# A change to a kernel

A Trainium2 kernel in raw Bass. Each change is traced through the code before it is run; then its result is given, and at the end why.

## The inputs

From the reference program:

~~~python
kernel_name = 'mk_decoder_preln_d1_seqx_r8_1fa57f'
~~~

The reference program's inputs, by name, type and shape:

~~~text
x: float32 [8, 128, 512]
ctx_4096: float32 [8, 128, 512]
mask_BxSxS2_bk0: bool [8, 128, 128]
L0_attn_freqs_cos: float32 [1, 64]
L0_attn_freqs_sin: float32 [1, 64]
L0_attn_wq: float32 [4096, 512]
L0_attn_wk: float32 [1024, 512]
L0_attn_wv: float32 [1024, 512]
L0_attn_wo: float32 [512, 4096]
L0_attn_k_cache: float32 [128, 32, 8, 128]
L0_attn_v_cache: float32 [128, 32, 8, 128]
L0_attn_block_idx: int32 [16]
L0_xattn_position_bias: float32 [32, 128, 128]
L0_xattn_ln_weight: float32 [512]
L0_xattn_w_q: float32 [4096, 512]
L0_xattn_w_k: float32 [4096, 512]
L0_xattn_w_v: float32 [4096, 512]
L0_xattn_w_out: float32 [512, 4096]
L0_ffn_W1: float32 [512, 2048]
L0_ffn_b1: float32 [2048]
L0_ffn_W2: float32 [2048, 512]
L0_ffn_b2: float32 [512]
~~~

## The kernel

This version passes the check below. Parts that the changes do not touch are left out, as marked.

~~~python
from contextlib import ExitStack
import concourse.bass as bass
from concourse import mybir
F32 = mybir.dt.float32
F32R = mybir.dt.float32r
U8 = mybir.dt.uint8
I32 = mybir.dt.int32
ALU = mybir.AluOpType
ACT = mybir.ActivationFunctionType
AX_X = mybir.AxisListType.X
P = 128
B, D = 8, 512
C = D // P
TOK = B * P
HALF = TOK // 2
NH, NKV = 32, 8
REP = NH // NKV
TOPK, BLOCK, NBLK = 16, 32, 128
T = TOPK * BLOCK + P
KT = T // P
KB = T // BLOCK
# ... lines 22 to 24 left out
UNITS = 2 * NH
# ... lines 26 to 29 left out
def decoder_layer(nc, x, ctxT, mask, fcos, fsin, wq, wk, wv, wo, kc, vc, bidx,
                  xbias, lnw, xwq, xwk, xwv, xwo, w1, b1, w2, b2, out):
    with ExitStack() as ctx:
        def sb(stack, name, shape, dt=F32):
            return stack.enter_context(nc.sbuf_tensor(name, shape, dt))
        def pair(stack, name, shape):
            return sb(stack, name + "_hi", shape, F32R), sb(stack, name + "_lo", shape, F32R)
        def sem(name):
# ... lines 38 to 81 stand in the diff
            xwk_raw = sb(ph, "xwk_raw", [P, 2, C, P])
            xwk_hi, xwk_lo = pair(ph, "xwk", [P, 2, C, P])
            xwq_raw = sb(ph, "xwq_raw", [P, 2, C, P])
# ... lines 85 to 91 stand in the diff
            anykey = sb(ph, "anykey", [P, B])
            sb(ph, "shift3", [P, 8])
# ... lines 94 to 100 stand in the diff
                xprob = sb(lo_, "xprob", [P, 2, 4, P])
                xscore = sb(lo_, "xscore", [P, 2, 4, P])
# ... lines 103 to 108 stand in the diff
            w1_hi, w1_lo = pair(ph, "w1", [P, 2, C, P])
            w2_raw = sb(ph, "w2_raw", [P, 2, D])
            w2_hi, w2_lo = pair(ph, "w2", [P, 2, D])
# ... lines 112 to 122 left out
        bank = ctx.enter_context(nc.psum_tensor("bank", [P, 8, 512], F32))
# ... lines 124 to 129 left out
        L = {}
# ... lines 131 to 133 left out
        s_rope = sem("rope_made")
        s_x0T, s_kvmm, s_knew, s_ktr, s_kvev = (sem(n) for n in (
            "x0_transposed", "kv_product", "knew_roped", "knew_transposed", "kv_evacuated"))
        s_wqraw = [sem(f"wqraw_in{i}") for i in range(2)]
        s_woraw = [sem(f"woraw_in{i}") for i in range(2)]
        s_factor, s_xnv = sem("factors_made"), sem("scaled_by_vector")
# ... lines 140 to 147 stand in the diff
        s_xraw = {n: [sem(f"x{n}raw_in{i}") for i in range(2)] for n in ("q", "k", "o", "bias")}
        s_xvraw = sem("xvraw_in")
        c = {n: sem("c_" + n) for n in (
            "qwhi", "qwlo", "kwhi", "kwlo", "vwhi", "vwlo", "owhi", "owlo", "comb", "S", "score", "max", "exp",
            "tr", "pThi", "pTlo", "pv", "ohi", "osum", "oThi", "oTlo", "q", "qhi", "qlo", "k", "khi", "klo", "v", "vhi", "vlo",
            "rinv", "wo", "y", "res")}
        s_w1raw = [sem(f"w1raw_in{i}") for i in range(2)]
        s_w2raw = [sem(f"w2raw_in{i}") for i in range(2)]
        s_b = sem("b2_in")
        s_b1 = sem("b1_in")
        f = {n: sem("f_" + n) for n in (
# ... lines 159 to 165 stand in the diff
        XT_bank, XQ_bank, XK_bank, XV_bank = (bank[:, i, :] for i in (2, 4, 5, 6))
        XO_last = bank[:, 3, :]
        XW_last = [bank[:, i, :] for i in (7, 5, 6, 4)]
        XW_bank = [bank[:, i, :] for i in (7, 7, 7, 4)]
        H_bank = [bank[:, 4 + i, :] for i in range(2)]
        Y_bank = [[bank[:, i, :] for i in banks] for banks in ((6, 7, 0, 1), (2, 3, 6, 7))]
        LN3_bank = (4, 5, 6, 7, 2, 3, 2, 3)
        def unit_of(n):
# ... lines 174 to 184 stand in the diff
            sp.dma_start(rope[:, 0, 0:64], fcos.partition_broadcast(P)).then_inc(s_rope_in, 16)
            sp.dma_start(rope[:, 1, 0:64], fsin.partition_broadcast(P)).then_inc(s_rope_in, 16)
            sp.dma_start(idx_sb[:, :], bidx).then_inc(s_idx_in, 16)
            for b in range(4):
                sp.dma_start(xacc[:, b, :], x[b]).then_inc(s_x[b], 16)
            sp.dma_start(wq_raw[:, 0], wq[0]).then_inc(s_wqraw[0], 16)
# ... lines 191 to 197 left out
            for t in range(TOPK):
# ... lines 199 to 204 left out
                if t == 3:
                    sp.dma_start(wq_raw[:, 1], wq[1]).then_inc(s_wqraw[1], 16)
# ... lines 207 to 209 left out
                             vc[bass.ds(blk, 1)].rearrange("a t n -> (a t) n")).then_inc(s_vcache, 16)
            for h in range(2):
# ... lines 212 to 217 stand in the diff
                h, hp = it * 4 + u // 2, (u // 2) % 2
                if not isinstance(h, int) or h + 3 < NH:
                    sp.wait_ge(a["rot"], h + 2)
                    sp.dma_start(wq_raw[:, (hp + 1) % 2],
                                 wq[bass.ds(h + 3, 1)].rearrange("a p c n -> (a p) c n"))\
                      .then_inc(s_wqraw[(hp + 1) % 2], 16)
                if not isinstance(h, int) or h + 2 < NH:
                    sp.wait_ge(a["wohi"], h + 1)
# ... lines 226 to 247 stand in the diff
            for h in range(2):
                sp.dma_start(bias_sb[:, h], xbias[h]).then_inc(s_xraw["bias"][h], 16)
            sp.dma_start(xwk_raw[:, 1], xwk[1]).then_inc(s_xraw["k"][1], 16)
            sp.dma_start(xwq_raw[:, 1], xwq[1]).then_inc(s_xraw["q"][1], 16)
            sp.wait_ge(a["wo"], LAST1)
# ... lines 253 to 308 left out
        def _(pool):
# ... lines 310 to 318 left out
            def rotate(h, hp, loads):
                pool.wait_ge(s_wqraw[hp], loads)
                if h is not None:
                    pool.wait_ge(a["wqhi"], h)
                    pool.wait_ge(a["wqlo"], h)
# ... lines 324 to 339 stand in the diff
            def split_lo(dst, raw, hi, hi_sem, h, lo_sem):
                pool.wait_ge(hi_sem, h + 1)
# ... lines 342 to 365 stand in the diff
            pool.wait_ge(s_mask, 16)
            g.tensor_scalar(negmask[:, :, :], mask_sb[:, :, :], -NEG, NEG, ALU.mult, ALU.add).then_inc(s_neg, 1)
            def bias_mask(n, slot, half, hp, loads):
                pool.wait_ge(s_xraw["bias"][hp], loads)
                g.tensor_tensor(comb[:, slot], bias_sb[:, hp].unsqueeze(1).to_broadcast([P, 4, P]),
# ... lines 371 to 376 stand in the diff
            def c_step(it, u):
                n = it * 4 + u
                h, hp = it * 2 + u // 2, (u // 2) % 2
                static = isinstance(h, int)
                if not static or n + 2 < UNITS:
                    pool.wait_ge(c["score"], n + 1)
                    h2, half2 = unit_of(n + 2) if static else (h + 1, u % 2)
                    loads = (h2 // 2 + 1 if static else it + (u // 2 + 1) // 2 + 1) * 16
# ... lines 385 to 417 left out
        def _(act):
            s = nc.scalar
            def copy(dst, src):
                return s.activation(dst, src, ACT.Copy)
# ... lines 422 to 430 left out
            def ln_scale(half, tiles):
                act.wait_ge(s_factor, half + 1)
                for b in tiles:
                    s.activation(xn2[:, b, :], xacc[:, b, :], ACT.Identity, bias=nrm[:, 4, b:b + 1],
                                 scale=nrm[:, 6, b:b + 1]).then_inc(L[2, "xn"], 1)
            def second_hi(half, chunks):
                for ch in chunks:
                    act.wait_ge(L[2, "tr"], 4 * half + ch + 1)
                    s.activation(xT_hi[:, ch, half * HALF:(half + 1) * HALF], LN2_bank[half][ch], ACT.Copy,
                                 scale=lnw_sb[:, ch:ch + 1]).then_inc(L[2, "hi"], 1)
# ... lines 441 to 453 left out
            def wq_split(h, hp):
                act.wait_ge(a["rot"], h + 1)
                copy(wq_hi[:, hp], wq_rot[:, :, :]).then_inc(a["wqhi"], 1)
            def raw_split(hi, raw, in_sem, loads, out_sem):
                act.wait_ge(in_sem, loads)
                copy(hi, raw).then_inc(out_sem, 1)
            def k_group(grp, slot):
                copy(K_hi[:, slot].rearrange("p (b t) -> p b t", t=BLOCK), K_all[:, :, grp, :]).then_inc(a["Khi"], 1)
# ... lines 462 to 472 stand in the diff
            first_sqrt(1, slice(0, 1))
            first_sqrt(2, slice(1, 4))
            act.wait_ge(L[1, "tr"], 1)
            copy(x0T[:, :, :], bank[:, ln_bank(1, 0), :].rearrange("p (c n) -> p c n", c=C)).then_inc(s_x0T, 1)
# ... lines 477 to 492 left out
            for i in range(2, 4):
                exps(0, 0, i)
            kv_evac(1)
            act.wait_ge(s_kvev, 4)
# ... lines 497 to 546 stand in the diff
            def xq_evac(n, k, cnt):
                act.wait_ge(c["q"], cnt)
                copy(xq_hi[:, k], XQ_bank).then_inc(c["qhi"], 1)
            def c_exps(n, slot):
                for i in range(4):
                    act.wait_ge(c["max"], n + 1)
                    s.activation(xprob[:, slot, i, :], xscore[:, slot, i, :], ACT.Exp,
                                 bias=negmax[:, slot, i:i + 1], scale=1.0,
                                 accum_out=rowsum[:, slot, i:i + 1]).then_inc(c["exp"], 1)
            def residual(tiles):
                for b in tiles:
                    act.wait_ge(L[2, "xn"], b + 1)
                    s.activation(xacc[:, b, :], xacc[:, b, :], ACT.Identity, bias=nrm[:, 9, b:b + 1],
                                 scale=nrm[:, 8, b:b + 1]).then_inc(c["res"], 1)
            def v_evac(half, j, cnt, src=XV_bank):
# ... lines 562 to 573 stand in the diff
            ln_sqrt(2, 3)
            v_evac(1, 0, 3, V_first[2])
# ... lines 576 to 586 left out
            def c_step(it, u):
# ... lines 588 to 590 left out
                more1, more2 = (not static or n + 1 < UNITS), (not static or n + 2 < UNITS)
# ... lines 592 to 626 left out
            def prob_hi(n):
                act.wait_ge(c["tr"], n + 1)
                copy(xpT[:, :, 0, :], XT_bank.rearrange("p (t n) -> p t n", t=4)).then_inc(c["pThi"], 1)
            def out_hi(n):
                act.wait_ge(c["pv"], n + 1)
                copy(xoT_hi[:, n % 2], XO_last).then_inc(c["oThi"], 1)
# ... lines 633 to 676 left out
        def _(dve):
# ... lines 678 to 732 left out
            def k_rope(m):
                dve.wait_ge(s_kvmm, m + 1)
                src = bank[:, 4 + m % 2, :].rearrange("p (g e n) -> p g e n", g=4, e=2)
# ... lines 736 to 739 left out
                for e in range(2):
                    cos = rope[:, 0, e * 64:(e + 1) * 64].unsqueeze(1).to_broadcast([P, 4, 64])
# ... lines 742 to 748 left out
                v.tensor_tensor(q_lo[:, k], M_bank, q_hi[:, k], ALU.subtract).then_inc(a["qlo"], 1)
            def k_group(grp, slot, cnt):
                dve.wait_ge(a["Khi"], cnt)
                v.tensor_tensor(K_lo[:, slot].rearrange("p (b t) -> p b t", t=BLOCK), K_all[:, :, grp, :],
                                K_hi[:, slot].rearrange("p (b t) -> p b t", t=BLOCK),
                                ALU.subtract).then_inc(a["Klo"], 1)
            def v_group(grp, slot, cnt):
                dve.wait_ge(a["Vhi"], cnt)
                v.tensor_tensor(V_lo[:, slot], V_all[:, :, bass.ds(grp * P, P)] if not isinstance(grp, int)
                                else V_all[:, :, grp * P:(grp + 1) * P],
                                V_hi[:, slot], ALU.subtract).then_inc(a["Vlo"], 1)
            def maxes(n, slot, i):
# ... lines 761 to 769 stand in the diff
                                       xacc[:, 4 * half + i, :], ALU.mult, ALU.add).then_inc(sems["y"], 1)
# ... lines 771 to 786 left out
            k_group(0, 0, 1)
# ... lines 788 to 832 stand in the diff
            ln_stats(0)
# ... lines 834 to 840 stand in the diff
                                xV_hi[:, half, 2 * j:2 * j + 2, :], ALU.subtract).then_inc(c["vlo"], 1)
            def xq_lo_evac(k, cnt):
                dve.wait_ge(c["qhi"], cnt)
                v.tensor_tensor(xq_lo[:, k], XQ_bank, xq_hi[:, k], ALU.subtract).then_inc(c["qlo"], 1)
# ... lines 845 to 860 left out
            def second_outer(half):
# ... lines 862 to 867 left out
                v.scalar_tensor_tensor(nrm[:, 4, sl], meanvar[:, sl, 0], -1.0, nrm[:, 6, sl],
                                       ALU.mult, ALU.mult).then_inc(s_factor, 1)
            def second_lo(half):
                for ch in range(C):
                    dve.wait_ge(L[2, "hi"], 4 * half + ch + 1)
                    cols = slice(half * HALF, (half + 1) * HALF)
# ... lines 874 to 884 stand in the diff
            xk_lo_evac(0, 1)
# ... lines 886 to 888 left out
            v_evac(1, 0, 3, V_first[2])
# ... lines 890 to 944 left out
                    v.tensor_tensor(xq_lo[:, k], XQ_bank, xq_hi[:, k], ALU.subtract).then_inc(c["qlo"], 1)
# ... lines 946 to 980 left out
                v.tensor_tensor(xoT_lo[:, n % 2], XO_last, xoT_hi[:, n % 2], ALU.subtract).then_inc(c["oTlo"], 1)
# ... lines 982 to 1059 left out
        def _(pe):
            t = nc.tensor
            def mm3(dst, w, m, start, stop):
                t.matmul(dst, w[0], m[0], start=start, stop=False)
                t.matmul(dst, w[0], m[1], start=False, stop=False)
                return t.matmul(dst, w[1], m[0], start=False, stop=stop)
# ... lines 1066 to 1098 left out
            def k_transpose(m):
                pe.wait_ge(s_knew, m + 1)
                if m:
                    pe.wait_ge(s_kvev, 3)
# ... lines 1103 to 1117 stand in the diff
                if m == 3:
                    pe.wait_ge(s_kvev, 1)
                pe.wait_ge(s_kvraw[m], 16)
                for ch in range(C):
                    last = t.matmul(bank[:, KV_BANK[m], :], x0T[:, ch, :], kv_raw[:, m, ch, :],
# ... lines 1123 to 1150 left out
            for i in range(2, 4):
                pe.wait_ge(a["exp"], i - 1)
                scores(0, 0, 0, i)
            k_transpose(1)
            def a_out(m, hp, i, M):
# ... lines 1156 to 1225 stand in the diff
                    pe.wait_ge(c["vlo"], cnt)
                for tt in range(2):
                    tok = (4 * half + 2 * j + tt) * P
                    for ch in range(C):
                        last = mm3(dst[:, tt * 2 * P:(tt + 1) * 2 * P], [z[:, ch, tok:tok + P] for z in cT],
                                   [z[:, ch, :] for z in (xwv_hi, xwv_lo)], ch == 0, ch == C - 1)
                last.then_inc(c["v"], 1)
# ... lines 1233 to 1248 left out
            def c_scores(n, k):
                pe.wait_ge(c["qlo"], n + 1)
                pe.wait_ge(c["klo"], n + 1)
                for i in range(4):
                    cols = slice(i * P, (i + 1) * P)
# ... lines 1254 to 1268 stand in the diff
            first_queries(0)
# ... lines 1270 to 1272 left out
            pe.wait_ge(c["vlo"], 3)
# ... lines 1274 to 1467 left out
~~~

## The check

Each version is built for the chip and then run in the instruction-level simulator with its race detector on. The run must end, and the outputs must be finite and agree with the reference within bounds. A version can fail by a data race, a semaphore race, a deadlock, NaN or inf, wrong values, a read of memory that it has not written, or a refusal by the build. The simulator fills memory that was never written with NaN and refuses most reads of bytes that still belong to an earlier tile.

## Change 1, to the kernel above

~~~diff
--- before.py
+++ after.py
@@ -38,44 +38,47 @@
             return ctx.enter_context(nc.semaphore(name))
         xacc = sb(ctx, "xacc", [P, B, D])
         xT_hi, xT_lo = pair(ctx, "xT", [P, C, TOK])
+        WX = 2 * C * P
+        wx_raw = sb(ctx, "wx_raw", [P, WX])
+        wx_hi = sb(ctx, "wx_hi", [P, WX + 128], F32R)
+        wx_lo = sb(ctx, "wx_lo", [P, WX + 128], F32R)
         ident = sb(ctx, "ident", [P, P])
         stats = sb(ctx, "stats", [P, B, 6])
         meanvar = sb(ctx, "meanvar", [P, B, 2])
         nrm = sb(ctx, "nrm", [P, 10, B])
         negmax = sb(ctx, "negmax", [P, 2, 4])
-        rowsum = sb(ctx, "rowsum", [P, 2, 4])
-        rinv = sb(ctx, "rinv", [P, 2, 4])
-        sb(ctx, "shift2", [P, 8])
+        rowsum = sb(ctx, "rowsum", [P, 4, 4])
+        rinv = sb(ctx, "rinv", [P, 4, 4])
+        idx_sb = sb(ctx, "idx_sb", [1, TOPK], I32)
+        sb(ctx, "shift2", [P, 40])
+        wq_raw, wq_hi, wq_lo = (z[:, 0:WX].rearrange("p (a c n) -> p a c n", a=2, c=C)
+                                for z in (wx_raw, wx_hi, wx_lo))
+        xwv_raw = wx_raw[:, :].rearrange("p (c n) -> p c n", c=C)
+        xwv_hi, xwv_lo = (z[:, 64:64 + WX].rearrange("p (c n) -> p c n", c=C) for z in (wx_hi, wx_lo))
         with ExitStack() as ph:
-            sb(ph, "shift1", [P, 80])
+            sb(ph, "shift1", [P, 32])
             K_all = sb(ph, "K_all", [P, KB, NKV, BLOCK])
             V_all = sb(ph, "V_all", [P, KT, NKV * P])
             K_hi, K_lo = pair(ph, "K", [P, 2, T])
             q_hi, q_lo = pair(ph, "q", [P, 2, HALF])
-            wq_raw = sb(ph, "wq_raw", [P, 2, C, P])
-            wq_cos = sb(ph, "wq_cos", [P, C, P])
+            wq_rot = sb(ph, "wq_rot", [P, C, P])
             wq_sin = sb(ph, "wq_sin", [P, C, P])
-            wq_rot = sb(ph, "wq_rot", [P, C, P])
-            wq_hi, wq_lo = pair(ph, "wq", [P, 2, C, P])
-            V_hi, V_lo = pair(ph, "V", [P, 2, KT, P])
             wo_raw = sb(ph, "wo_raw", [P, 2, D])
-            wo_hi, wo_lo = pair(ph, "wo", [P, 2, D])
             rope = sb(ph, "rope", [P, 2, P])
             ropeq = sb(ph, "ropeq", [P, 2, P])
-            idx_sb = sb(ph, "idx_sb", [1, TOPK], I32)
-            sb(ph, "shift5", [P, 112])
+            V_hi, V_lo = pair(ph, "V", [P, 2, KT, P])
+            wo_hi, wo_lo = pair(ph, "wo", [P, 2, D])
             with ExitStack() as pro:
+                knew = sb(pro, "knew", [P, 3, D])
                 kv_raw = sb(pro, "kv_raw", [P, 4, C, D])
-                knew = sb(pro, "knew", [P, 3, D])
                 xn1 = sb(pro, "xn1", [P, B, D])
                 x0T = sb(pro, "x0T", [P, C, P])
             with ExitStack() as lo_:
-                prob = sb(lo_, "prob", [P, 2, 4, T])
-                pT_hi, pT_lo = pair(lo_, "pT", [P, KT, HALF])
+                pT_lo = sb(lo_, "pT_lo", [P, 2, KT, HALF], F32R)
+                pT_hi = sb(lo_, "pT_hi", [P, KT, HALF], F32R)
                 oT_hi, oT_lo = pair(lo_, "oT", [P, HALF])
-                sb(lo_, "ahead3", [P, 64])
-                xwv_raw = sb(lo_, "xwv_raw", [P, C, 2 * P])
-                xwv_hi, xwv_lo = pair(lo_, "xwv", [P, C, 2 * P])
+                probT = sb(lo_, "probT", [P, 2, KB, P])
+                prob = sb(lo_, "prob", [P, 2, T])
         with ExitStack() as ph:
             cT_hi, cT_lo = pair(ph, "cT", [P, C, TOK])
             c_raw = sb(ph, "c_raw", [P, 2, TOK])
@@ -85,7 +88,6 @@
             xwq_hi, xwq_lo = pair(ph, "xwq", [P, 2, C, P])
             bias_sb = sb(ph, "bias_sb", [P, 2, P])
             mask_sb = sb(ph, "mask_sb", [P, B, P], U8)
-            negmask = sb(ph, "negmask", [P, B, P])
             lnw_sb = sb(ph, "lnw_sb", [P, D])
             xwo_raw = sb(ph, "xwo_raw", [P, 2, D])
             xwo_hi, xwo_lo = pair(ph, "xwo", [P, 2, D])
@@ -94,7 +96,6 @@
             comb = sb(ph, "comb", [P, 2, 4, P])
             xq_hi, xq_lo = pair(ph, "xq", [P, 2, HALF])
             xk = sb(ph, "xk", [P, 2, 4, 2, P], F32R)
-            xV_hi, xV_lo = pair(ph, "xV", [P, 2, 4, 2 * P])
             with ExitStack() as pro:
                 xn2 = sb(pro, "xn2", [P, B, D])
             with ExitStack() as lo_:
@@ -103,6 +104,9 @@
                 xpT = sb(lo_, "xpT", [P, 4, 2, P], F32R)
                 xo = sb(lo_, "xo", [P, 2, 4, P])
                 xoT_hi, xoT_lo = pair(lo_, "xoT", [P, 2, HALF])
+                xV_hi, xV_lo = pair(lo_, "xV", [P, 2, 4, 2 * P])
+                sb(lo_, "shift5", [P, 64])
+                negmask = sb(lo_, "negmask", [P, B, P])
         with ExitStack() as ph:
             sb(ph, "shift6", [P, 80])
             w1_raw = sb(ph, "w1_raw", [P, 2, C, P])
@@ -140,8 +144,9 @@
         c_res1 = sem("c_res_half1")
         a_rot1, c_r1, c_s1 = sem("a_rot_products"), sem("c_reciprocal"), sem("c_score_hi")
         a = {n: sem("a_" + n) for n in (
-            "Khi", "Klo", "Vhi", "Vlo", "rot", "wqhi", "wqlo", "wohi", "wolo", "S", "max", "exp", "tr",
+            "Khi", "Klo", "Vhi", "Vlo", "rot", "wqhi", "wqlo", "wohi", "wolo", "S", "max", "exp", "turned",
             "pThi", "pTlo", "pv", "oThi", "oTlo", "q", "qhi", "qlo", "rinv", "wo", "y")}
+        s_pT = [sem(f"pT_in{i}") for i in range(2)]
         s_ctx, s_mask, s_lnw = [sem(f"ctx_in{i}") for i in range(2)], sem("mask_in"), sem("lnw_in")
         s_lasto, s_xb = sem("last_outputs_scaled"), sem("residual_and_bias")
         s_chi, s_clo, s_neg, s_any = sem("ctx_hi_made"), sem("ctx_lo_made"), sem("negmask_made"), sem("anykey_made")
@@ -159,7 +164,8 @@
             "w1hi", "w1lo", "w2hi", "w2lo", "h", "gelu", "hhi", "hlo", "y", "ysum", "sum", "finite", "fin")}
         s_out = sem("out_written")
         S_bank = [bank[:, 2 * i:2 * i + 2, 0:TH] for i in range(2)]
-        T_bank = [bank[:, 4 + i, :] for i in range(2)]
+        W_bank = [bank[:, 4 + i, :] for i in range(2)]
+        W_last = [bank[:, i, :] for i in (0, 1, 2, 4)]
         O_bank, M_bank = bank[:, 6, :], bank[:, 7, :]
         XS_bank = bank[:, 0:2, :].rearrange("p b (t n) -> p (b t) n", t=2)
         XO_bank = bank[:, 2:4, :].rearrange("p b (t n) -> p (b t) n", t=2)
@@ -174,11 +180,16 @@
             last = {UNITS - 4: (NH - 2, 0), UNITS - 3: (NH - 1, 0), UNITS - 2: (NH - 2, 1), UNITS - 1: (NH - 1, 1)}
             return last[n] if n in last else (n // 2, n % 2)
         LN2_bank = [[bank[:, i, :] for i in banks] for banks in ((0, 1, 2, 3), (2, 3, 7, 6))]
-        V_first = [bank[:, i, :] for i in (4, 6, 7, 5)]
+        V_first = [bank[:, i, :] for i in (7, 3, 6, 5)]
         def ln_bank(p, b):
             return LN3_bank[b] if p == 3 else b % 4
         KV_BANK = (4, 5, 4, 6)
         LAST1 = 4 * UNITS
+        TURN = 16 * 16
+        def by_quarter(t):
+            return t.rearrange("p (i t n) -> p i t n", i=4, t=4)
+        def by_token(t):
+            return t.rearrange("p (t i n) -> p i t n", t=4, i=4)
         block = ctx.enter_context(nc.Block())
         @block.sync
         def _(sp):
@@ -212,6 +223,15 @@
                 sp.dma_start(wo_raw[:, h], wo[h]).then_inc(s_woraw[h], 16)
             sp.wait_ge(a["rot"], 1)
             sp.dma_start(wq_raw[:, 0], wq[2]).then_inc(s_wqraw[0], 16)
+            def a_turn(n, it, u):
+                sp.wait_ge(a["turned"], 4 * n + 4)
+                if not isinstance(n, int) or n > 1:
+                    sp.wait_ge(a["pv"], n - 1)
+                for i in range(4):
+                    for j in range(4):
+                        from_ = probT[i * 32:(i + 1) * 32, u % 2].rearrange("p (t j) n -> p t j n", j=4)[:, :, j, :]
+                        sp.dma_start(pT_lo[j * 32:(j + 1) * 32, u % 2, :, i * P:(i + 1) * P].bitcast(F32), from_)\
+                          .then_inc(s_pT[u % 2], 16)
             def a_load(it, u):
                 if u % 2:
                     return
@@ -226,22 +246,35 @@
                     sp.wait_ge(a["wolo"], h + 1)
                     sp.dma_start(wo_raw[:, hp], wo[bass.ds(h + 2, 1)].rearrange("a p n -> (a p) n"))\
                       .then_inc(s_woraw[hp], 16)
+            def c_first(n):
+                if n == UNITS - 6:
+                    sp.wait_ge(a["Vlo"], NH // 2)
+                    for ch in range(2):
+                        sp.dma_start(c_raw[:, ch, :], ctxT[:, ch, :]).then_inc(s_ctx[ch], 16)
+                    sp.wait_ge(a["rot"], NH)
+                    sp.dma_start(xwv_raw[:, :, :], xwv[0]).then_inc(s_xvraw, 16)
+                if UNITS - 4 <= n < UNITS - 2:
+                    ch = n - (UNITS - 6)
+                    sp.wait_ge(s_clo, ch - 1)
+                    sp.dma_start(c_raw[:, ch % 2, :], ctxT[:, ch, :]).then_inc(s_ctx[ch % 2], 16)
+            sp.wait_ge(s_ktr, 2)
+            a_turn(0, 0, 0)
             a_load(0, 0)
-            with sp.Fori(0, 7) as it:
+            for u in range(1, 9):
+                a_turn(u, 0, u)
+                a_load(0, u)
+            with sp.Fori(1, 7) as it:
                 for u in range(1, 9):
+                    a_turn(it * 8 + u, it, u)
                     a_load(it, u)
             for u in range(1, 8):
+                if u == 7:
+                    sp.wait_ge(a["S"], LAST1)
+                    sp.dma_start(xwk_raw[:, 0], xwk[0]).then_inc(s_xraw["k"][0], 16)
+                    sp.dma_start(xwq_raw[:, 0], xwq[0]).then_inc(s_xraw["q"][0], 16)
+                a_turn(56 + u, 7, u)
                 a_load(7, u)
-            for ch in range(C):
-                if ch == 0:
-                    sp.wait_ge(a["Vlo"], NH // 2)
-                    sp.dma_start(xwv_raw[:, :, :], xwv[0]).then_inc(s_xvraw, 16)
-                elif ch >= 2:
-                    sp.wait_ge(s_clo, ch - 1)
-                sp.dma_start(c_raw[:, ch % 2, :], ctxT[:, ch, :]).then_inc(s_ctx[ch % 2], 16)
-            sp.wait_ge(a["S"], LAST1)
-            sp.dma_start(xwk_raw[:, 0], xwk[0]).then_inc(s_xraw["k"][0], 16)
-            sp.dma_start(xwq_raw[:, 0], xwq[0]).then_inc(s_xraw["q"][0], 16)
+                c_first(56 + u)
             sp.dma_start(mask_sb[:, :, :], mask).then_inc(s_mask, 16)
             for ch in range(C):
                 sp.dma_start(lnw_sb[:, ch:ch + 1], lnw[ch * P:(ch + 1) * P].rearrange("(p a) -> p a", a=1)).then_inc(s_lnw, 16)
@@ -324,16 +357,17 @@
                 cos = ropeq[:, 0, :].unsqueeze(1).to_broadcast([P, C, P])
                 src = wq_raw[:, hp]
                 half = P // 2
-                g.tensor_tensor(wq_cos[:, :, :], src, cos, ALU.mult)
+                g.tensor_tensor(wq_rot[:, :, :], src, cos, ALU.mult)
                 for e in range(2):
                     s_ = ropeq[:, 1, e * half:(e + 1) * half].unsqueeze(1).to_broadcast([P, C, half])
                     last = g.tensor_tensor(wq_sin[:, :, e * half:(e + 1) * half],
                                            src[:, :, (1 - e) * half:(2 - e) * half], s_, ALU.mult)
                 return last
-            def split_wq(h, hp, loads, first=False):
+            def rotate_wq(h, hp, loads, first=False):
                 rotate(None if first else h, hp, loads).then_inc(a_rot1, 1)
                 pool.wait_ge(a_rot1, h + 1)
-                g.tensor_tensor(wq_rot[:, :, :], wq_cos[:, :, :], wq_sin[:, :, :], ALU.add).then_inc(a["rot"], 1)
+                g.tensor_tensor(wq_rot[:, :, :], wq_rot[:, :, :], wq_sin[:, :, :], ALU.add).then_inc(a["rot"], 1)
+            def low_wq(h, hp):
                 pool.wait_ge(a["wqhi"], h + 1)
                 pool.wait_ge(a["rot"], h + 1)
                 g.tensor_tensor(wq_lo[:, hp], wq_rot[:, :, :], wq_hi[:, hp], ALU.subtract).then_inc(a["wqlo"], 1)
@@ -342,24 +376,38 @@
                 g.tensor_tensor(dst, raw, hi, ALU.subtract).then_inc(lo_sem, 1)
             pool.wait_ge(s_rope, 1)
             for h in range(2):
-                split_wq(h, h, 16, first=(h == 0))
+                rotate_wq(h, h, 16, first=(h == 0))
+                low_wq(h, h)
             split_lo(wo_lo[:, 0], wo_raw[:, 0], wo_hi[:, 0], a["wohi"], 0, a["wolo"])
+            rotate_wq(2, 0, 32)
             def a_step(it, u):
+                n = it * 8 + u
                 h, hp = it * 4 + u // 2, (u // 2) % 2
-                if u % 2 == 0 and (not isinstance(h, int) or h + 2 < NH):
-                    split_wq(h + 2, hp, (it * 2 + u // 4 + 2) * 16)
-                if u % 2 == 1 and (not isinstance(h, int) or h + 1 < NH):
-                    split_lo(wo_lo[:, 1 - hp], wo_raw[:, 1 - hp], wo_hi[:, 1 - hp], a["wohi"], h + 1, a["wolo"])
-                if isinstance(h, int) and UNITS - 6 <= it * 8 + u < UNITS - 2:
-                    ch = it * 8 + u - (UNITS - 6)
+                static = isinstance(n, int)
+                if not static or n:
+                    for j in range(KT):
+                        pool.wait_ge(a["pThi"], KT * n - KT + j + 1)
+                        g.tensor_tensor(pT_lo[:, (u - 1) % 2, j, :], pT_lo[:, (u - 1) % 2, j, :].bitcast(F32),
+                                        pT_hi[:, j, :], ALU.subtract).then_inc(a["pTlo"], 1)
+                if u % 2 == 0:
+                    if not static or h + 2 < NH:
+                        low_wq(h + 2, hp)
+                    if not static or 0 < h < NH:
+                        split_lo(wo_lo[:, hp], wo_raw[:, hp], wo_hi[:, hp], a["wohi"], h, a["wolo"])
+                elif not static or h + 3 < NH:
+                    rotate_wq(h + 3, 1 - hp, (it * 2 + (u // 2 + 1) // 2 + 2) * 16)
+                if static and UNITS - 5 <= n < UNITS - 1:
+                    ch = n - (UNITS - 5)
                     split_lo(cT_lo[:, ch, :], c_raw[:, ch % 2, :], cT_hi[:, ch, :], s_chi, ch, s_clo)
-            a_step(0, 0)
-            with pool.Fori(0, 7) as it:
+            for u in range(9):
+                a_step(0, u)
+            with pool.Fori(1, 7) as it:
                 for u in range(1, 9):
                     a_step(it, u)
-            for u in range(1, 8):
+            for u in range(1, 9):
                 a_step(7, u)
-            split_lo(xwv_lo[:, :, :], xwv_raw[:, :, :], xwv_hi[:, :, :], c["vwhi"], 0, c["vwlo"])
+                if u == 6:
+                    split_lo(xwv_lo[:, :, :], xwv_raw[:, :, :], xwv_hi[:, :, :], c["vwhi"], 0, c["vwlo"])
             for h in range(2):
                 split_lo(xwk_lo[:, h], xwk_raw[:, h], xwk_hi[:, h], c["kwhi"], h, c["kwlo"])
                 split_lo(xwq_lo[:, h], xwq_raw[:, h], xwq_hi[:, h], c["qwhi"], h, c["qwlo"])
@@ -371,6 +419,7 @@
                                 negmask[:, 4 * half:4 * half + 4, :], ALU.add).then_inc(c["comb"], 1)
             pool.wait_ge(s_neg, 1)
             pool.wait_ge(s_factor, 1)
+            pool.wait_ge(a["wo"], LAST1)
             for n in range(2):
                 bias_mask(n, n, n, 0, 16)
             split_lo(xwo_lo[:, 0], xwo_raw[:, 0], xwo_hi[:, 0], c["owhi"], 0, c["owlo"])
@@ -462,11 +511,13 @@
             def v_group(grp, slot):
                 copy(V_hi[:, slot], V_all[:, :, bass.ds(grp * P, P)] if not isinstance(grp, int)
                      else V_all[:, :, grp * P:(grp + 1) * P]).then_inc(a["Vhi"], 1)
-            def exps(n, slot, i):
+            def exps(n, u, i):
                 act.wait_ge(a["max"], 4 * n + i + 1)
-                s.activation(prob[:, slot, i, :].rearrange("p (a t) -> p a t", a=2), S_bank[i % 2], ACT.Exp,
-                             bias=negmax[:, slot, i:i + 1], scale=1.0,
-                             accum_out=rowsum[:, slot, i:i + 1]).then_inc(a["exp"], 1)
+                if not isinstance(n, int) or 4 * n + i > 1:
+                    act.wait_ge(a["turned"], 4 * n + i - 1)
+                s.activation(prob[:, i % 2, :].rearrange("p (a t) -> p a t", a=2), S_bank[i % 2], ACT.Exp,
+                             bias=negmax[:, u % 2, i:i + 1], scale=1.0,
+                             accum_out=rowsum[:, u % 4, i:i + 1]).then_inc(a["exp"], 1)
             def q_evac(n, k, cnt):
                 act.wait_ge(a["q"], cnt)
                 copy(q_hi[:, k], M_bank).then_inc(a["qhi"], 1)
@@ -497,50 +548,63 @@
             act.wait_ge(s_vcache, 16 * TOPK)
             v_group(0, 0)
             raw_split(wo_hi[:, 0], wo_raw[:, 0], s_woraw[0], 16, a["wohi"])
+            def out_hi(m):
+                act.wait_ge(a["pv"], m + 1)
+                copy(by_token(oT_hi[:, :]), by_quarter(O_bank)).then_inc(a["oThi"], 1)
             def a_step(it, u):
                 n, k = it * 8 + u, u % 2
                 h, hp = it * 4 + u // 2, (u // 2) % 2
                 static = isinstance(n, int)
                 more1, more2 = (not static or n + 1 < UNITS), (not static or n + 2 < UNITS)
-                if not (static and n == 0):
-                    act.wait_ge(a["pv"], n)
-                    copy(oT_hi[:, :], O_bank).then_inc(a["oThi"], 1)
-                for j in range(KT):
+                def prob_hi(j):
+                    if static and n == 0:
+                        return
                     if j == 0:
-                        if more1:
-                            exps(n + 1, 1 - k, 0)
-                        if more2:
-                            act.wait_ge(a["q"], n + 3)
-                            copy(q_hi[:, k], M_bank).then_inc(a["qhi"], 1)
-                    if static and n == UNITS - 1 and j == 3:
-                        raw_split(xwv_hi[:, :, :], xwv_raw[:, :, :], s_xvraw, 16, c["vwhi"])
-                        for h_ in range(2):
-                            raw_split(xwk_hi[:, h_], xwk_raw[:, h_], s_xraw["k"][h_], 16, c["kwhi"])
-                            raw_split(xwq_hi[:, h_], xwq_raw[:, h_], s_xraw["q"][h_], 16, c["qwhi"])
-                    act.wait_ge(a["tr"], KT * n + j + 1)
-                    copy(pT_hi[:, j, :], T_bank[j % 2 if k == 0 else (j + 1) % 2]).then_inc(a["pThi"], 1)
-                    if 0 < j < 4 and more1:
-                        exps(n + 1, 1 - k, j)
-                if k == 0 and (not static or h + 2 < NH):
-                    wq_split(h + 2, hp)
-                if k == 1 and (not static or h + 1 < NH):
-                    raw_split(wo_hi[:, 1 - hp], wo_raw[:, 1 - hp], s_woraw[1 - hp],
-                              (it * 2 + (u // 2 + 1) // 2 + 1) * 16, a["wohi"])
-                if u % 4 == 0 and (not static or n // 4 + 1 < UNITS // 4):
-                    k_group(it + (u // 4 + 1) // 2, (u // 4 + 1) % 2)
-                    v_group(it + (u // 4 + 1) // 2, (u // 4 + 1) % 2)
-                if static and UNITS - 6 <= n < UNITS - 2:
-                    ch = n - (UNITS - 6)
+                        act.wait_ge(s_pT[(u - 1) % 2], (it * 4 + (u - 1) // 2 + 1) * TURN)
+                        if not static or n > 1:
+                            act.wait_ge(a["pv"], n - 1)
+                    copy(pT_hi[:, j, :], pT_lo[:, (u - 1) % 2, j, :].bitcast(F32)).then_inc(a["pThi"], 1)
+                if not static or n > 1:
+                    out_hi(n - 2)
+                for j in range(4):
+                    prob_hi(j)
+                    if j == 2:
+                        prob_hi(4)
+                    if more1:
+                        exps(n + 1, u + 1, j)
+                    if j == 1 and more2:
+                        act.wait_ge(a["q"], n + 3)
+                        copy(q_hi[:, k], M_bank).then_inc(a["qhi"], 1)
+                    if j == 2 and k == 0:
+                        if not static or h + 2 < NH:
+                            wq_split(h + 2, hp)
+                        if not static or 0 < h < NH:
+                            raw_split(wo_hi[:, hp], wo_raw[:, hp], s_woraw[hp], (it * 2 + u // 4 + 1) * 16, a["wohi"])
+                if u % 2 == 1 and (not static or n // 4 + 1 < UNITS // 4):
+                    pair_ = (it + (u // 4 + 1) // 2, (u // 4 + 1) % 2)
+                    last_ = static and n // 4 + 2 == UNITS // 4
+                    if u % 4 == 1:
+                        k_group(*pair_)
+                    if u % 4 == (1 if last_ else 3):
+                        v_group(*pair_)
+                if static and UNITS - 5 <= n < UNITS - 1:
+                    ch = n - (UNITS - 5)
                     act.wait_ge(s_ctx[ch % 2], 16 * (ch // 2 + 1))
                     copy(cT_hi[:, ch, :], c_raw[:, ch % 2, :]).then_inc(s_chi, 1)
-            a_step(0, 0)
-            with act.Fori(0, 7) as it:
+            for u in range(9):
+                a_step(0, u)
+            with act.Fori(1, 7) as it:
                 for u in range(1, 9):
                     a_step(it, u)
-            for u in range(1, 8):
+            for u in range(1, 9):
                 a_step(7, u)
-            act.wait_ge(a["pv"], UNITS)
-            copy(oT_hi[:, :], O_bank).then_inc(a["oThi"], 1)
+                if u == 6:
+                    raw_split(xwv_hi[:, :, :], xwv_raw[:, :, :], s_xvraw, 16, c["vwhi"])
+            for h_ in range(2):
+                raw_split(xwk_hi[:, h_], xwk_raw[:, h_], s_xraw["k"][h_], 16, c["kwhi"])
+                raw_split(xwq_hi[:, h_], xwq_raw[:, h_], s_xraw["q"][h_], 16, c["qwhi"])
+                if h_ == 0:
+                    out_hi(UNITS - 1)
             def k_evac(n, k, cnt):
                 act.wait_ge(c["k"], cnt)
                 copy(xk[:, k, :, 0, :], XK_bank.rearrange("p (t n) -> p t n", t=4)).then_inc(c["khi"], 1)
@@ -562,12 +626,11 @@
                 act.wait_ge(c["v"], cnt)
                 copy(xV_hi[:, half, 2 * j:2 * j + 2, :],
                      src.rearrange("p (t n) -> p t n", t=2)).then_inc(c["vhi"], 1)
+            v_evac(0, 0, 1, V_first[0])
             ln_sqrt(2, 1)
-            v_evac(0, 0, 1, V_first[0])
+            v_evac(0, 1, 2, V_first[1])
             ln_sqrt(2, 2)
-            ln_scale(0, range(3))
-            v_evac(0, 1, 2, V_first[1])
-            ln_scale(0, (3,))
+            ln_scale(0, range(4))
             k_evac(0, 0, 1)
             act.wait_ge(s_lnw, 16 * C)
             second_hi(0, range(4))
@@ -761,9 +824,16 @@
                 dve.wait_ge(a["S"], 4 * n + i + 1)
                 v.tensor_reduce(negmax[:, slot, i:i + 1], S_bank[i % 2], mybir.AxisListType.XY, ALU.max,
                                 negate=True).then_inc(a["max"], 1)
+            def turn(n, it, u, i):
+                dve.wait_ge(a["exp"], 4 * n + i + 1)
+                if i == 0 and (not isinstance(n, int) or n > 1):
+                    dve.wait_ge(s_pT[u % 2], (it * 4 + u // 2) * TURN)
+                v.transpose(probT[:, u % 2, :, i * 32:(i + 1) * 32],
+                            prob[:, i % 2, :].rearrange("p (j n) -> p j n", n=32)).then_inc(a["turned"], 1)
             def out_lo(n):
                 dve.wait_ge(a["oThi"], n)
-                v.tensor_tensor(oT_lo[:, :], O_bank, oT_hi[:, :], ALU.subtract).then_inc(a["oTlo"], 1)
+                v.tensor_tensor(by_token(oT_lo[:, :]), by_quarter(O_bank), by_token(oT_hi[:, :]), ALU.subtract)\
+                 .then_inc(a["oTlo"], 1)
             def accumulate(sems, m, k, half, i, M, cnt):
                 dve.wait_ge(sems["wo"], 4 * m + i + 1)
                 v.scalar_tensor_tensor(xacc[:, 4 * half + i, :], M, rinv[:, k, i:i + 1],
@@ -788,45 +858,49 @@
             k_rope(1)
             for i in range(2):
                 maxes(0, 0, i)
+            turn(0, 0, 0, 0)
             q_lo_evac(1, 2)
-            for i in range(2, 4):
-                maxes(0, 0, i)
+            maxes(0, 0, 2)
+            turn(0, 0, 0, 1)
+            maxes(0, 0, 3)
+            turn(0, 0, 0, 2)
             v_group(0, 0, 1)
             def a_step(it, u):
                 n, k = it * 8 + u, u % 2
                 static = isinstance(n, int)
                 more1, more2 = (not static or n + 1 < UNITS), (not static or n + 2 < UNITS)
-                first = static and n == 0
-                for j in range(KT):
-                    if j < 4 and more1:
+                here, outs = (not static or n < UNITS), (not static or n > 1)
+                if here:
+                    turn(n, it, u, 3)
+                if outs:
+                    out_lo(n - 1)
+                if here:
+                    v.reciprocal(rinv[:, u % 4, :], rowsum[:, u % 4, :]).then_inc(a["rinv"], 1)
+                for j in range(4):
+                    if more1:
                         maxes(n + 1, 1 - k, j)
-                    if j == 0:
-                        if not first:
-                            out_lo(n)
-                        dve.wait_ge(a["exp"], 4 * n + 4)
-                        v.reciprocal(rinv[:, k, :], rowsum[:, k, :]).then_inc(a["rinv"], 1)
-                        if u % 2 == 1 and (not static or n // 4 + 1 < UNITS // 4):
-                            pair_ = (it + (u // 4 + 1) // 2, (u // 4 + 1) % 2, it * 2 + u // 4 + 2)
-                            last_ = static and n // 4 + 2 == UNITS // 4
-                            if u % 4 == 1:
-                                k_group(*pair_)
-                            if u % 4 == (1 if last_ else 3):
-                                v_group(*pair_)
-                        if more2:
-                            dve.wait_ge(a["qhi"], n + 3)
-                            v.tensor_tensor(q_lo[:, k], M_bank, q_hi[:, k], ALU.subtract).then_inc(a["qlo"], 1)
-                    elif not first:
-                        if j == 1:
-                            dve.wait_ge(a["rinv"], n)
-                        accumulate(a, n - 1, 1 - k, 1 - k, j - 1, M_bank, None)
-                    dve.wait_ge(a["pThi"], KT * n + j + 1)
-                    v.tensor_tensor(pT_lo[:, j, :], T_bank[j % 2 if k == 0 else (j + 1) % 2], pT_hi[:, j, :],
-                                    ALU.subtract).then_inc(a["pTlo"], 1)
-            a_step(0, 0)
-            with dve.Fori(0, 7) as it:
+                    if j == 1 and more2:
+                        dve.wait_ge(a["qhi"], n + 3)
+                        v.tensor_tensor(q_lo[:, k], M_bank, q_hi[:, k], ALU.subtract).then_inc(a["qlo"], 1)
+                    if outs:
+                        if j == 0:
+                            dve.wait_ge(a["rinv"], n - 1)
+                        accumulate(a, n - 2, (u + 2) % 4, k, j, W_bank[j % 2], None)
+                    if more1 and j < 3:
+                        turn(n + 1, it, u + 1, j)
+                if u % 2 == 1 and (not static or n // 4 + 1 < UNITS // 4):
+                    pair_ = (it + (u // 4 + 1) // 2, (u // 4 + 1) % 2, it * 2 + u // 4 + 2)
+                    last_ = static and n // 4 + 2 == UNITS // 4
+                    if u % 4 == 1:
+                        k_group(*pair_)
+                    if u % 4 == (1 if last_ else 3):
+                        v_group(*pair_)
+            for u in range(9):
+                a_step(0, u)
+            with dve.Fori(1, 7) as it:
                 for u in range(1, 9):
                     a_step(it, u)
-            for u in range(1, 8):
+            for u in range(1, 9):
                 a_step(7, u)
             dve.wait_ge(a["rinv"], UNITS)
             dve.wait_ge(a["y"], LAST1 - 4)
@@ -834,7 +908,7 @@
             out_lo(UNITS)
             def last_attention(tiles):
                 for i in tiles:
-                    accumulate(a, UNITS - 1, 1, 1, i, bank[:, i, :], None)
+                    accumulate(a, UNITS - 1, 3, 1, i, W_last[i], None)
             def v_evac(half, j, cnt, src=XV_bank):
                 dve.wait_ge(c["vhi"], cnt)
                 v.tensor_tensor(xV_lo[:, half, 2 * j:2 * j + 2, :], src.rearrange("p (t n) -> p t n", t=2),
@@ -874,11 +948,11 @@
                     v.scalar_tensor_tensor(xT_lo[:, ch, cols], LN2_bank[half][ch], lnw_sb[:, ch:ch + 1],
                                            xT_hi[:, ch, cols], ALU.mult, ALU.subtract).then_inc(L[2, "lo"], 1)
             second_variance(0)
+            v_evac(0, 0, 1, V_first[0])
             second_inner(0)
-            v_evac(0, 0, 1, V_first[0])
+            v_evac(0, 1, 2, V_first[1])
             second_outer(0)
             last_attention(range(4))
-            v_evac(0, 1, 2, V_first[1])
             dve.wait_ge(a["y"], LAST1)
             ln_stats(1)
             second_variance(1)
@@ -1103,15 +1177,14 @@
                 for g_ in range(4):
                     last = t.transpose(bank[:, 6, g_ * P:(g_ + 1) * P], knew[:, 2, g_ * P:(g_ + 1) * P], ident[:, :])
                 last.then_inc(s_ktr, 1)
-            def queries(m, h, hp, half, meanwhile=None):
+            def queries(m, h, hp, half, chunks=range(C)):
                 pe.wait_ge(a["wqlo"], h + 1)
                 cols = slice(half * HALF, (half + 1) * HALF)
-                for ch in range(C):
+                for ch in chunks:
                     last = mm3(M_bank, [z[:, hp, ch, :] for z in (wq_hi, wq_lo)], [z[:, ch, cols] for z in xT],
                                ch == 0, ch == C - 1)
-                    if ch == 0 and meanwhile:
-                        meanwhile()
-                last.then_inc(a["q"], 1)
+                if C - 1 in chunks:
+                    last.then_inc(a["q"], 1)
             def kv_product(m):
                 if m == 2:
                     pe.wait_ge(s_knew, 1)
@@ -1156,70 +1229,52 @@
                 last = mm3(M, [z[:, i * P:(i + 1) * P] for z in (oT_hi, oT_lo)],
                            [z[:, hp, :] for z in (wo_hi, wo_lo)], True, True)
                 last.then_inc(a["wo"], 1)
+            def pv(m, it, u, j):
+                if j == 0:
+                    if not isinstance(m, int) or m:
+                        pe.wait_ge(a["oTlo"], m)
+                    if u % 4 == 0:
+                        pe.wait_ge(a["Vlo"], it * 2 + u // 4 + 1)
+                pe.wait_ge(a["pTlo"], KT * m + j + 1)
+                last = mm3(O_bank, [z[:, (u // 4) % 2, j, :] for z in (V_hi, V_lo)],
+                           [pT_hi[:, j, :], pT_lo[:, u % 2, j, :]], j == 0, j == KT - 1)
+                if j == KT - 1:
+                    last.then_inc(a["pv"], 1)
+            def head_out(m, h, hp, i, M):
+                if i == 0:
+                    pe.wait_ge(a["oTlo"], m + 1)
+                    pe.wait_ge(a["wolo"], h + 1)
+                if not isinstance(m, int) or 4 * m + i > 1:
+                    pe.wait_ge(a["y"], 4 * m + i - 1)
+                a_out(m, hp, i, M)
             def a_step(it, u):
                 n, k = it * 8 + u, u % 2
                 h = it * 4 + u // 2
                 static = isinstance(n, int)
                 more1, more2 = (not static or n + 1 < UNITS), (not static or n + 2 < UNITS)
-                first = static and n == 0
-                ks = (u // 4) % 2
-                for j in range(KT):
-                    if j < 4 and more1:
+                values_, outs = (not static or n > 0), (not static or n > 1)
+                for j in range(4):
+                    if more1:
                         if j == 0:
                             pe.wait_ge(a["qlo"], n + 2)
                             if u % 4 == 3:
                                 pe.wait_ge(a["Klo"], it * 2 + u // 4 + 2)
                         pe.wait_ge(a["exp"], 4 * n + 4 + j - 1)
                         scores(n + 1, 1 - k, ((u + 1) // 4) % 2, j)
-                    if j == 0:
-                        def late_pv():
-                            pv(n - 1, 1 - k, ((u - 1) // 4) % 2, KT - 1, it, u - 1)
-                        if not first and not more2:
-                            late_pv()
-                        if more2:
-                            if first:
-                                pe.wait_ge(a["qlo"], 2)
-                            elif not static or n > 1:
-                                pe.wait_ge(a["y"], 4 * n - 4)
-                            queries(n + 2, h + 1, ((u + 2) // 2) % 2, k, None if first else late_pv)
-                    if j == 0:
-                        pe.wait_ge(a["exp"], 4 * n + 4)
-                    if not (first and j < 2):
-                        pe.wait_ge(a["pTlo"], KT * n + j - 1)
-                    for i in range(4):
-                        last = t.transpose(T_bank[j % 2 if k == 0 else (j + 1) % 2][:, i * P:(i + 1) * P],
-                                           prob[:, k, i, j * P:(j + 1) * P], ident[:, :])
-                    last.then_inc(a["tr"], 1)
-                    if j and not first:
-                        if j == 1:
-                            pe.wait_ge(a["oTlo"], n)
-                            pe.wait_ge(a["qlo"], min(n + 3, UNITS) if static else n + 3)
-                            if k == 1:
-                                pe.wait_ge(a["wolo"], h + 1)
-                        else:
-                            pe.wait_ge(a["y"], 4 * n - 4 + j - 1)
-                        a_out(n - 1, ((u - 1) // 2) % 2, j - 1, M_bank)
-                    if j:
-                        pv(n, k, ks, j - 1, it, u)
-            def pv(n, k, ks, j, it, u):
-                if j == 0:
-                    if not isinstance(n, int) or n:
-                        pe.wait_ge(a["oTlo"], n)
-                    if u % 4 == 0:
-                        pe.wait_ge(a["Vlo"], it * 2 + u // 4 + 1)
-                pe.wait_ge(a["pTlo"], KT * n + j + 1)
-                last = mm3(O_bank, [z[:, ks, j, :] for z in (V_hi, V_lo)], [z[:, j, :] for z in (pT_hi, pT_lo)],
-                           j == 0, j == KT - 1)
-                if j == KT - 1:
-                    last.then_inc(a["pv"], 1)
+                    if more2 and j < 2:
+                        queries(n + 2, h + 1, ((u + 2) // 2) % 2, k, (2 * j, 2 * j + 1))
+                    if outs:
+                        head_out(n - 2, h - 1, ((u - 2) // 2) % 2, j, W_bank[j % 2])
+                    if values_:
+                        for t_ in ((), (0,), (1, 2), (3, 4))[j]:
+                            pv(n - 1, it, u - 1, t_)
             for u in range(9):
                 a_step(0, u)
             with pe.Fori(1, 7) as it:
                 for u in range(1, 9):
                     a_step(it, u)
-            for u in range(1, 8):
+            for u in range(1, 7):
                 a_step(7, u)
-            pv(UNITS - 1, 1, 1, KT - 1, 7, 7)
             cT = (cT_hi, cT_lo)
             def values(half, j, cnt, dst=XV_bank):
                 if cnt is not None:
@@ -1254,15 +1309,26 @@
                     t.matmul(XS_bank[:, i, :], xq_hi[:, k, cols], xk[:, k, i], start=True, stop=False)
                     last = t.matmul(XS_bank[:, i, :], xq_lo[:, k, cols], xk[:, k, i], start=False, stop=True)
                 last.then_inc(c["S"], 1)
+            n = UNITS - 1
+            for i in range(4):
+                head_out(n - 2, (n - 2) // 2, ((n - 2) // 2) % 2, i, W_bank[i % 2])
             pe.wait_ge(s_clo, C)
             pe.wait_ge(c["vwlo"], 1)
             values(0, 0, None, V_first[0])
-            pe.wait_ge(a["oTlo"], UNITS)
+            for j in range(KT):
+                pv(n - 1, 7, 6, j)
+            pe.wait_ge(a["exp"], LAST1)
+            values(0, 1, None, V_first[1])
             for i in range(4):
-                a_out(UNITS - 1, 1, i, bank[:, i, :])
-            values(0, 1, None, V_first[1])
+                head_out(n - 1, (n - 1) // 2, ((n - 1) // 2) % 2, i, W_bank[i % 2])
+            for j in range(KT):
+                pv(n, 7, 7, j)
+            pe.wait_ge(a["y"], LAST1 - 4)
             c_keys(0, 0, 0)
+            for i in range(4):
+                head_out(n, n // 2, (n // 2) % 2, i, W_last[i])
             pe.wait_ge(a["y"], LAST1)
+            pe.wait_ge(c["vlo"], 2)
             second_transpose(0)
             values(1, 0, None, V_first[2])
             pe.wait_ge(c["vlo"], 1)
~~~

### Trace

1. The diff in order.
- Allocation: `wx_raw/hi/lo` move to the outer stack and serve both wq and xwv. `rowsum`/`rinv` get four slots. `wq_cos` goes. `pT_lo` becomes [P,2,5,512], `probT` is new, `prob` shrinks to [P,2,640]. `xV` and `negmask` move into `lo_`.
- Names: `a["turned"]`, `s_pT[2]`, `W_bank` (4,5), `W_last` (0,1,2,4), new `V_first`, `TURN` = 256.
- SP: `a_turn` issues 16 DMAs from `probT` to `pT_lo`; `c_first` takes over the context loads.
- Pool: `rotate_wq`/`low_wq`; the `pT_lo` subtraction comes from DVE.
- ACT: `prob_hi`, `out_hi`, new placing of `exps`, wo and V/K groups.
- DVE: `turn`, permuted `out_lo`, `accumulate` two units late.
- PE: transposes removed, `pv` one unit late, `head_out` two late, new epilogue.

2. Is the transposed layout right? T = 640, KT = 5, KB = 20. `v.transpose` acts on 32×32 blocks, so `probT[32q+r, slot, b, 32i+c]` holds token 32q+c of tile i, key 32b+r. The DMA takes quadrant `i` and blocks b = 4t+j to partitions 32j.., columns `i*P`. Column order in `pT` is therefore (quarter, tile, 32). `copy(by_token(oT_hi), by_quarter(O_bank))` puts that back to tile·128 + quarter·32 + c. The order closes.

3. DMA counts: 16 DMAs × 16 = 256 = `TURN`. Unit 0 brings `s_pT[0]` to 256; ACT at n=1 waits (0+0+1)·256. At n=9 (it=1, u=1) it waits (4+0+1)·256 = 1280 on slot 0, which has had units 0,2,4,6,8: five. The full total is awaited, so partial increments from DMAs in flight cannot satisfy it. The next batch on that slot needs `a["turned"]` for n+2, and `turn` at i = 0 first waits for the older batch.

4. `prob` and `probT` reuse: `exps` index 4n+i waits `turned` ≥ 4n+i−1, the release of the same `i % 2` slot. `turn(n,..,0)` waits `(it*4 + u//2)*TURN`; for n=2 that is 256, unit 0's DMAs. Both slots are released before they are rewritten.

5. `pT_lo` reuse by SP: n=2 waits `a["pv"]` ≥ 1, the end of `pv(0)`, which read slot 0. In a middle trip n=10 waits 9, `pv(8)`. ACT's write of `pT_hi` at step n waits `pv` ≥ n−1, so unit n−2 is done. Slot reuse between units is closed; the order of chunks inside one unit is separate.

6. Order of chunks on ACT. The lines are `for j in range(4): prob_hi(j)`, then `if j == 2: prob_hi(4)`. Hence the copies run 0, 1, 2, 4, 3, each with `.then_inc(a["pThi"], 1)`. Does every consumer allow for that? Pool runs `for j in range(KT): pool.wait_ge(a["pThi"], KT * n - KT + j + 1)` and then reads `pT_hi[:, j, :]`.
At n=1 the counter goes: chunk 0 → 1, chunk 1 → 2, chunk 2 → 3, chunk 4 → 4, chunk 3 → 5. Pool's j=3 waits for 4, which chunk 4's copy meets.

7. Could another wait hold Pool for chunk 3? Between chunk 4 and chunk 3 ACT runs `exps(n + 1, u + 1, 2)`, then at even k `wq_split` and maybe a wo split. Pool's loop has no other wait between j=2 and j=3. Pool then subtracts `pT_hi[:, 3, :]` before ACT wrote it, and stores over `pT_lo[:, slot, 3, :]`, which ACT has still to read for its own `prob_hi(3)`. So there is an unordered read against write on `pT_hi[3]`, and a write against read on `pT_lo[3]`. ACT does not wait on `pTlo`, so nothing orders the pair from the other side.
At n=10 the base is 45: Pool's j=3 waits 49, and ACT's fourth increment is again chunk 4. At n=64 the base is 315; Pool waits 319, with the same permutation, though `more1` is false and the gap is shorter.

8. Does j=4 suffer? It waits base+5, by which time all are made. PE's `pv` waits `pTlo`; for j=3 that passes on Pool's fourth increment, so PE may also read `pT_hi[3]` before or during ACT's copy. The same hole reaches a second reader.

9. What does Pool find at the first trip? In the `lo_` layout `pT_hi[3]` starts at 20480 + 3·2048 = 26624 bytes from the `lo_` base. `kv_raw` sits at 6144 to 38912, so those bytes were loaded and hold finite inputs. NaN is not the first symptom; the missing order is.

10. Remaining places. `rinv[(u+2)%4]` is (n−2)%4, and `rinv` ≥ n−1 covers it. `W_bank[i%2]` waits `y` ≥ 4m+i−1, the release of that bank. `pv` at j = 0 waits `oTlo` ≥ m, covering `O_bank`. `queries` is reached after `qlo` ≥ n+2, so `M_bank` is free.
wq: `rotate_wq(h+3)` at u=1 wants 32 on slot 1, heads 1 and 3; the u=0 `a_load` issues wq[3] after `rot` ≥ 2. wo: h=1 is split at n=2, and `head_out` of head 1 waits `wolo` ≥ 2 at n=4.

11. Cycle check: DVE at step n needs PE's step n−1 for `oThi`; PE's `pv(n-1)` needs Pool at n, which needs ACT at n and SP's turn n−1, fed by `turned` 4n at the start of DVE's step n−... more exactly, `turn(n-1,..,3)` opens DVE's step n−1. No loop appears. The prologue order of `kv_product(3)` against the first `turn`, which overlays `kv_raw` and `xn1`, lies in lines left out.

12. Weighing. The chunk order of step 6 recurs in every unit from the first, and Pool is released a whole `exps` too early. The unordered accesses are met before any output is compared, and stale high parts would spoil values only later. The forecast is a data race between Pool and ACT on `pT_hi[:, 3]` and `pT_lo[.., 3]`.

Verdict before the run: it fails with a data race (chance of passing: 5 in 100).

### Result

The version read memory that it had not written, or went out of bounds.

~~~text
RuntimeError: Attempt to read data for sbuf tensor pT_hi (id: 42) accessed memory that's potentially conflicting with
  - kv_raw (line 34, 
~~~

## Trying a fix

Step 6 found this fault: with `prob_hi(4)` under `if j == 2:`, Pool's fourth count admits an unwritten `pT_hi[:, 3, :]`, whose bytes 26624 to 28672 still belong to `kv_raw`. The message is cut after "line 34". The copies must run in index order.

~~~diff
--- before.py
+++ after.py
@@ -569,5 +569,5 @@
                 for j in range(4):
                     prob_hi(j)
-                    if j == 2:
+                    if j == 3:
                         prob_hi(4)
                     if more1:
~~~

Copies now run 0 to 4, so each `pThi` count names its chunk for Pool, and `pTlo` does so for PE. Chunk 4 now follows `exps(n + 1, u + 1, 2)`, whose scores PE issues before `pv` of chunks 3 and 4, so no wait cycle arises; counts and space are unchanged. The remaining risk is a prologue overlay race in left-out lines or an epilogue fault not reached before. Chance of passing: 87 in 100.

The patched version failed with a data race.

~~~text
RaceCondition: Single-core race (core 0)
WRITE(mask_sb) without proper synchronization with prior op READ(wo_raw) which is Pool instruction #512, but this WRITE is only synchronized with Pool instructions through #511. The current op is SDMA packets on HWDGE queue of SP (qSPDynamicHW) engines 0,1,2,3,4,5,6,7,8,9,10,11,12,13,14,15 (#1142 on engine 0).
Prior Instruction I-1744 :  PL TensorTensor wait:S[a_wohi]>=32 out=[dt.float32r@wo_lo_set+512:[[1024, 128], [1, 512]]] in=[dt.float32@wo_raw_set+512:[[1024, 128], [1, 512]], dt.float32r@wo_hi_set+512:[[1024, 128], [1, 512]]] op=AluOpType.subtract  update:S[a_wolo]++1
Current Instruction I-896 :  SP DMACopy out=[dt.uint8@mask_sb_set:[[1024, 128], [1, 1024]]] in=[dt.uint8@in_mask_set:[[1024, 128], [1, 1024]]] queue=qSPDynamicHW mode=Copy oob_is_err=True cce_op=AluOpType.bypass single_packet=False ant_dge_precooked=True  update:S[mask_in]+=16
~~~

### A second try, on top of the first

The first fault is gone: the run is now past the `pT_hi` read, and a fault that it hid shows in the tail. The phases share space. `wo_raw` spans bytes 63616 to 67712 of the first, and `mask_sb` 66560 to 67584 of the second, inside slot 1. Pool's `#512` is the wo split of head 31 at n = 62 (`a_wohi>=32`), after the five subtractions for unit 61. SP's last `a_turn` waits `a["pv"]` at 62, which covers those subtractions and so ends at `#511`. Change 1 put the wo split behind them and moved SP's context loads, so the mask DMA is unordered with it. SP must wait for `a["wolo"]` at `NH`, which follows ACT's read too. Placed before `mask`, that wait also covers `lnw_sb` and `bias_sb`, which reach `wo_raw` as well.

~~~diff
--- before.py
+++ after.py
@@ -276,4 +276,5 @@
                 a_load(7, u)
                 c_first(56 + u)
+            sp.wait_ge(a["wolo"], NH)
             sp.dma_start(mask_sb[:, :, :], mask).then_inc(s_mask, 16)
             for ch in range(C):
~~~

The 32nd `wolo` count comes from Pool at n = 62, which needs no DMA that SP issues after this wait, so no cycle arises. Counts and space are unchanged. The printed overlays after it hold: `negmask` over `prob` follows `turned` at 256, and `comb` follows `a["wo"]` at `LAST1`. The remaining risk is another unordered reuse in the epilogue, or in left-out lines of the later phases. Chance of passing: 86 in 100.

The patched version passed the check.

The run confirms that both edits together pass; neither was run on a chip. The patch cures both faults. It gives up the early copy of chunk 4, and the mask load now waits for Pool's last wo split.

The second cause rightly names the moved split, but the moved context loads play no part: their `s_clo` waits reach only 2, which Pool gives at n = 60, before the split. The new layout is the other half of the cause: before the change `mask_sb` lay at the same bytes, 66560 to 67584, inside `wq_sin`, not `wo_raw`.

## Why change 1 failed

The first rule is from the code: a counter gives only how many copies finished, so each consumer must wait for a count that cannot be reached before its own chunk is made. With one threshold per chunk, as here, producer and consumer must number the chunks alike. Before the change ACT copied in the order of `for j in range(KT)`, and DVE subtracted in the same order.

The second rule is that a write into reused space must be ordered after every use, read or write, of whatever lay there. `wq_sin` is read by Pool's rotation, and `a["S"]` at `LAST1` already stands behind that through `wqlo` and the queries. With `wo_raw` moved under the mask, the last reader became Pool's wo split, which neither `a["S"]` at `LAST1` nor `a["pv"]` at 62 covers.

A chip can be harmed (not run). The Trainium skill's architecture overview says engines run in parallel and synchronise only through semaphores. Pool can subtract a `pT_hi[3]` that ACT has not yet made and overwrite the `pT_lo` chunk that ACT has still to copy. The mask load can also replace part of head 31's `wo_raw` before Pool has read it.

The trace in hindsight. Steps 6 and 7 reached the cause of the first failure, and their counts hold: 4 at n = 1, 49 at n = 10, 319 at n = 64. The wrong forecast of the symptom came from steps 9 and 12. Step 9 placed `pT_hi[3]` correctly inside `kv_raw`, then argued that those bytes hold "finite inputs".

It did not apply the stated check, which "refuses most reads of bytes that still belong to an earlier tile". At n = 1 no earlier unit has written chunk 3, so the refusal can come at the first early read. From n = 2 the chunk holds the tile's own older data, and the race detector or the value comparison would have to find the fault.

Step 10 checked the wo slots only against the attention loop. It did not lay the second phase's tensors over the first's, which would have put `mask_sb` on `wo_raw` and shown the second fault.

To carry over. When a producer's loop is reordered but its copies share one counting semaphore, list the increments beside each consumer's threshold and index. If a read can come early, check whether on the first trip its bytes still belong to an earlier overlaid tensor, since that refusal can come before any race report. When tensors move, recompute which later writes land on them, and check that each such write is ordered after every use of what now lies there.
